# A change to a kernel

A Trainium2 kernel in raw Bass. Each change is traced through the code before it is run; then its result is given, and at the end why.

## The inputs

From the reference program:

~~~python
kernel_name = 'mk_cond_resid_d2_seqx_r4_1578d0'
~~~

The reference program's inputs, by name, type and shape:

~~~text
x: float32 [8, 256, 1024]
condB_coeff: float32 [8]
itok_B_0_23: int32 [8]
mask_Bx4096x4096_ik1: int32 [8, 1024, 1024]
L0_cond_W: float32 [1024, 1024]
L0_cond_b: float32 [1024]
L1_cond_W: float32 [1024, 1024]
L1_cond_b: float32 [1024]
L1_cond_lora_As: float32 [32, 1024, 16]
L1_cond_lora_Bs: float32 [32, 16, 1024]
~~~

## The kernel

This version passes the check below.

~~~python
from contextlib import ExitStack
import concourse.bass as bass
from concourse import mybir
ALU = mybir.AluOpType
ACT = mybir.ActivationFunctionType
F32 = mybir.dt.float32
F32R = mybir.dt.float32r
I32 = mybir.dt.int32
P = 128
BANK = 512
RING = 4
SCALING = 2.0
def cond_residual_two_layers(nc, x, coeff, slot_ids, mask, w0, b0, w1, b1, lora_a, lora_b, out):
    NB, T, D = x.shape
    SLOTS, _, R = lora_a.shape
    KT = D // P
    ST = T // P
    NH = D // BANK
    PAIR = BANK // T
    XG = KT // PAIR
    NG = 3
    EDGES = (0, 352, 696, R + D)
    WG = 2 * KT
    W1C = 2 * NH
    LR = 4 * R
    KS = LR + 2
    assert PAIR == 2 and ST == 2 and NH == 2 and XG == 4 and LR == 64
    with ExitStack() as ctx:
        def sb(name, shape, dt):
            return ctx.enter_context(nc.sbuf_tensor(name, shape, dt))
        def sem(name):
            return ctx.enter_context(nc.semaphore(name))
        ident = sb("ident", [P, P], F32)
        coeff_all = sb("coeff_all", [P, NB], F32)
        coeff_pairs = sb("coeff_pairs", [P, NB, 2], F32)
        coeff_now = sb("coeff_now", [P, 2], F32)
        ids = sb("ids", [1, NB], I32)
        b0_rows = sb("b0_rows", [KT, P], F32)
        b0_cols = sb("b0_cols", [P, KT], F32)
        w_stage = sb("w_stage", [P, 2, 2 * D], F32)
        w0_t = sb("w0_t", [P, KT, D], F32)
        w1_hi = sb("w1_hi", [P, KT, R + D], F32R)
        w1_lo = sb("w1_lo", [P, KT, R + D], F32R)
        masks = sb("masks", [P, RING, D], I32)
        sums = masks[:].bitcast(F32)
        wc_hi = sb("wc_hi", [P, RING, D], F32R)
        wc_lo = sb("wc_lo", [P, RING, D], F32R)
        x_rows = sb("x_rows", [P, ST, D], F32)
        x_hi = sb("x_hi", [P, KT, T], F32R)
        x_lo = sb("x_lo", [P, KT, T], F32R)
        y_hi = sb("y_hi", [P, KT, T], F32R)
        y_lo = sb("y_lo", [P, KT, T], F32R)
        a_raw = sb("a_raw", [P, KT, R], F32)
        b_raw = sb("b_raw", [P, D], F32)
        b_stack = sb("b_stack", [P, D], F32R)
        h_rows = sb("h_rows", [P, ST, KS], F32R)
        h_stack = sb("h_stack", [KS, T], F32R)
        z_rows = sb("z_rows", [P, ST, D], F32)
        y_ps = [ctx.enter_context(nc.psum_tensor(f"y_ps{j}", [P, BANK], F32)) for j in range(XG)]
        z_ps = [ctx.enter_context(nc.psum_tensor(f"z_ps{j}", [P, BANK], F32)) for j in range(NG)]
        t_ps = ctx.enter_context(nc.psum_tensor("t_ps", [P, BANK], F32))
        consts_in = sem("consts_in")
        ids_in = sem("ids_in")
        b1_in = sem("b1_in")
        x_part_in = [sem(f"x_part_in{g}") for g in range(XG)]
        x_in = sem("x_in")
        w0_in = [sem(f"w0_in{k}") for k in range(KT)]
        w1_in = [sem(f"w1_in{c}") for c in range(W1C)]
        mask_in = [sem(f"mask_in{j}") for j in range(RING)]
        lora_in = sem("lora_in")
        z_out = [sem(f"z_out{s}") for s in range(ST)]
        ident_zero = sem("ident_zero")
        ident_done = sem("ident_done")
        pairs_done = sem("pairs_done")
        b1_done = sem("b1_done")
        ones_done = sem("ones_done")
        diag_done = sem("diag_done")
        lora_hi_done = sem("lora_hi_done")
        lora_lo_done = sem("lora_lo_done")
        b0_ps = sem("b0_ps")
        b0_done = sem("b0_done")
        wt_ps = sem("wt_ps")
        w0_left = sem("w0_left")
        w0_right = sem("w0_right")
        w1_hi_done = sem("w1_hi_done")
        w1_lo_done = sem("w1_lo_done")
        xt_ps = sem("xt_ps")
        x_hi_done = sem("x_hi_done")
        x_lo_done = sem("x_lo_done")
        coeff_set = sem("coeff_set")
        signed_done = sem("signed_done")
        sum_done = sem("sum_done")
        wc_hi_done = sem("wc_hi_done")
        wc_lo_done = sem("wc_lo_done")
        block_used = sem("block_used")
        y_full = sem("y_full")
        y_hi_done = sem("y_hi_done")
        y_lo_done = sem("y_lo_done")
        h_full = sem("h_full")
        h_hi_done = sem("h_hi_done")
        h_lo_done = sem("h_lo_done")
        ht_ps = sem("ht_ps")
        h_stacked = sem("h_stacked")
        z_full = sem("z_full")
        z_done = sem("z_done")
        x_v = x.rearrange("b (s p) d -> b p s d", p=P)
        mask_v = mask.rearrange("b (k p) o -> b k p o", p=P)
        out_v = out.rearrange("b (s p) n -> b s p n", p=P)
        w0_v = w0.rearrange("(a p) (q c) -> q p a c", p=P, c=P)
        w1_v = w1.rearrange("(h a p) (q c) -> h q p a c", p=P, h=NH, c=BANK)
        la_v = lora_a.rearrange("s (k p) r -> s p k r", p=P)
        stages = [w_stage[:, 0], w_stage[:, 1], z_rows[:].rearrange("p s n -> p (s n)")]
        w0_blocks = [stages[k // 2 % 3][:, k % 2 * D:(k % 2 + 1) * D].rearrange("p (a c) -> p a c", c=P)
                     for k in range(KT)]
        w1_chunks = [stages[(c + 1) % 3].rearrange("p (a c) -> p a c", c=BANK) for c in range(W1C)]
        def need(eng, s, n):
            if not (isinstance(n, int) and n <= 0):
                eng.wait_ge(s, n)
        def weight_bank(j):
            if j < WG:
                return z_ps[j % 2]
            return (z_ps + [t_ps])[j % 4] if j < WG + KT else y_ps[j % 4]
        def x_bank(b, g):
            if isinstance(b, int) and b == 0:
                return (t_ps, z_ps[2])[g % 2]
            return (t_ps, z_ps[2], t_ps, y_ps[3])[g]
        def block_read(eng, b, k):
            if k < 0:
                b, k = b - 1, k + KT
            if isinstance(b, int) and b < 0:
                return
            if k == KT - 1:
                eng.wait_ge(y_full, XG * b + XG)
            else:
                eng.wait_ge(block_used, (KT - 1) * b + k + 1)
        block = ctx.enter_context(nc.Block())
        @block.sync
        def _(sp):
            def load_x(b):
                need(sp, xt_ps, XG * b)
                sp.dma_start(x_rows[:], x_v[bass.ds(b, 1)].rearrange("a p s d -> (a p) s d")).then_inc(x_in, 16)
            def load_mask(b, k):
                need(sp, wc_lo_done, KT * b + k - RING + 1)
                sp.dma_start(masks[:, k % RING, :],
                             mask_v[bass.ds(b, 1), k].rearrange("a p o -> (a p) o")).then_inc(mask_in[k % RING], 16)
            def load_w0(k):
                need(sp, wt_ps, 2 * (k // 2 * 2 - 4))
                sp.dma_start(w0_blocks[k], w0_v[k]).then_inc(w0_in[k], 16)
            def load_w1(c):
                sp.wait_ge(wt_ps, 4 * (c + 2))
                sp.dma_start(w1_chunks[c], w1_v[c // 2, c % 2]).then_inc(w1_in[c], 16)
            def load_lora(b):
                slot = sp.value_load(ids[0:1, bass.ds(b, 1)], min_val=0, max_val=SLOTS - 1)
                need(sp, lora_lo_done, 2 * b)
                sp.dma_start(a_raw[:], la_v[bass.ds(slot, 1)].rearrange("a p k r -> (a p) k r")).then_inc(lora_in, 16)
                for j in range(4):
                    sp.dma_start(b_raw[j * R:(j + 1) * R, :],
                                 lora_b[bass.ds(slot, 1)].rearrange("a r o -> (a r) o")).then_inc(lora_in, 16)
            XC = D // XG
            for g in range(XG):
                sp.dma_start(x_rows[:, :, g * XC:(g + 1) * XC],
                             x_v[0][:, :, g * XC:(g + 1) * XC]).then_inc(x_part_in[g], 16)
                load_w0(g)
                load_mask(0, g)
            load_w0(4)
            load_mask(0, 4)
            load_w0(5)
            load_w0(6)
            sp.wait_ge(ids_in, 16)
            load_lora(0)
            load_mask(0, 5)
            load_w0(7)
            load_w1(0)
            load_mask(0, 6)
            load_mask(0, 7)
            load_w1(1)
            load_mask(1, 0)
            load_x(1)
            load_w1(2)
            load_mask(1, 1)
            load_w1(3)
            for k in range(2, KT):
                load_mask(1, k)
            with sp.Fori(1, NB - 1) as b:
                load_lora(b)
                load_x(b + 1)
                for k in range(KT):
                    load_mask(b + 1, k)
            load_lora(NB - 1)
        @block.gpsimd
        def _(pool):
            pool.memset(ident[:], 0.0).then_inc(ident_zero, 1)
            pool.wait_ge(ident_zero, 1)
            pool.affine_select(out=ident[:], in_=ident[:], compare_op=ALU.not_equal, fill=1.0, base=0,
                               pattern=[[-1, P]], channel_multiplier=1).then_inc(ident_done, 1)
            pool.wait_ge(consts_in, 32)
            pool.tensor_scalar(coeff_pairs[:, :, 0], coeff_all[:], 2.0, None, ALU.mult).then_inc(pairs_done, 1)
            pool.tensor_scalar(coeff_pairs[:, :, 1], coeff_all[:], -1.0, None, ALU.mult).then_inc(pairs_done, 1)
            pool.wait_ge(ident_done, 1)
            for k in range(KT):
                pool.wait_ge(w0_in[k], 16)
                blk = w0_blocks[k][:, k, :]
                pool.tensor_tensor(blk, blk, ident[:], ALU.add).then_inc(diag_done, 1)
            pool.wait_ge(diag_done, KT)
            pool.wait_ge(b1_in, 32)
            pool.tensor_copy(b_stack[LR:KS, :], b_raw[LR:KS, :]).then_inc(b1_done, 1)
            pool.wait_ge(b1_done, 1)
            pool.tensor_tensor(b_stack[LR:KS, :], b_raw[LR:KS, :], b_stack[LR:KS, :].bitcast(F32),
                               ALU.subtract).then_inc(b1_done, 1)
            pool.wait_ge(b1_done, 2)
            pool.tensor_copy(b_stack[LR:LR + 1, :], b_raw[LR:LR + 1, :]).then_inc(b1_done, 1)
            pool.wait_ge(b1_done, 3)
            def raise_w1(c):
                pool.wait_ge(w1_in[c], 16)
                for n in range(4):
                    blk = w1_chunks[c][:, n, n * P:(n + 1) * P]
                    pool.tensor_tensor(blk, blk, ident[:], ALU.add).then_inc(diag_done, 1)
            def lora_low(b):
                pool.wait_ge(lora_hi_done, 2 * (b + 1))
                pool.tensor_tensor(w1_lo[:, :, 0:R], a_raw[:], w1_hi[:, :, 0:R].bitcast(F32),
                                   ALU.subtract).then_inc(lora_lo_done, 1)
                pool.wait_ge(lora_lo_done, 2 * b + 1)
                pool.tensor_tensor(b_stack[2 * R:LR, :], b_raw[2 * R:LR, :],
                                   b_stack[2 * R:LR, :].bitcast(F32), ALU.subtract).then_inc(lora_lo_done, 1)
            raise_w1(0)
            lora_low(0)
            pool.wait_ge(lora_lo_done, 2)
            raise_w1(3)
            pool.wait_ge(diag_done, KT + 8)
            with pool.Fori(1, NB) as b:
                lora_low(b)
        @block.tensor
        def _(pe):
            def weight_group(j):
                if j < WG:
                    k, h = divmod(j, 2)
                    src = [w0_blocks[k][:, 4 * h + n, :] for n in range(4)]
                    if h == 0:
                        pe.wait_ge(w0_in[k], 16)
                        pe.wait_ge(diag_done, k + 1)
                else:
                    c, g = divmod(j - WG, 4)
                    src = [w1_chunks[c][:, n, g * P:(g + 1) * P] for n in range(4)]
                    if g == 0:
                        pe.wait_ge(w1_in[c], 16)
                        pe.wait_ge(diag_done, KT + (4, 4, 4, 8)[c])
                bank = weight_bank(j)
                if j < WG + 2:
                    need(pe, (w0_left, w0_right)[j % 2], j // 2)
                elif j < WG + 4:
                    pe.wait_ge(x_lo_done, XG)
                elif WG + KT <= j < WG + KT + 4:
                    pe.wait_ge(y_lo_done, PAIR * (j - WG - KT + 1))
                else:
                    pe.wait_ge(w1_lo_done, j - WG - 3)
                for n in range(4):
                    ins = pe.transpose(bank[:, n * P:(n + 1) * P], src[n], ident[:])
                ins.then_inc(wt_ps, 1)
            def x_group(b, g, first=False):
                if isinstance(b, int) and b == 0:
                    pe.wait_ge(x_part_in[g], 16)
                elif g == 0:
                    pe.wait_ge(x_in, 16 * b)
                if first:
                    if b == 0:
                        need(pe, x_lo_done, g - 1)
                    else:
                        pe.wait_ge(w1_lo_done, (8, 7, 8, 16)[g])
                if g == 1 and not (first and b == 0):
                    need(pe, z_done, NG * ST * (b - 1))
                if g == 2 and not (first and b == 0):
                    pe.wait_ge(x_lo_done, XG * b + 1)
                bank = x_bank(b, g)
                for n in range(PAIR):
                    for s in range(ST):
                        ins = pe.transpose(bank[:, n * T + s * P:n * T + (s + 1) * P],
                                           x_rows[:, s, (PAIR * g + n) * P:(PAIR * g + n + 1) * P], ident[:])
                ins.then_inc(xt_ps, 1)
            def layer0_block(b, k):
                if isinstance(b, int) and b == 0 and k % PAIR == 0:
                    pe.wait_ge(x_lo_done, k // PAIR + 1)
                elif k == 0:
                    pe.wait_ge(x_lo_done, XG * (b + 1))
                if k == 0:
                    need(pe, y_lo_done, KT * b)
                pe.wait_ge(wc_lo_done, KT * b + k + 1)
                for o in range(KT):
                    acc = y_ps[o // PAIR][:, (o % PAIR) * T:(o % PAIR + 1) * T]
                    for n, (w, xs) in enumerate(((wc_hi, x_hi), (wc_hi, x_lo), (wc_lo, x_hi))):
                        ins = pe.matmul(acc, w[:, k % RING, o * P:(o + 1) * P], xs[:, k, :],
                                        start=(k == 0 and o % PAIR == 0 and n == 0),
                                        stop=(k == KT - 1 and n == 2), skip_group_check=True)
                    if k == KT - 1 and o % PAIR == PAIR - 1:
                        ins.then_inc(y_full, 1)
                if k < KT - 1:
                    ins.then_inc(block_used, 1)
            def layer1_group(b, s, g, ks=range(KT), first=False, last=False):
                if ks[0] == 0:
                    need(pe, z_done, NG * (ST * b + s - 1) + g + 1)
                    if g == 2 and s == 0 and not last:
                        pe.wait_ge(x_lo_done, XG * (b + 1) + 2)
                    if s == 0 and g == 0:
                        pe.wait_ge(lora_lo_done, 2 * (b + 1))
                    if first and s == 0:
                        pe.wait_ge(w1_lo_done, (KT, 2 * KT, 2 * KT)[g])
                for k in ks:
                    if s == 0 and g == 0:
                        pe.wait_ge(y_lo_done, KT * b + k + 1)
                    for n, (ys, w) in enumerate(((y_hi, w1_hi), (y_hi, w1_lo), (y_lo, w1_hi))):
                        ins = pe.matmul(z_ps[g][:, 0:EDGES[g + 1] - EDGES[g]], ys[:, k, s * P:(s + 1) * P],
                                        w[:, k, EDGES[g]:EDGES[g + 1]],
                                        start=(k == 0 and n == 0), stop=(g == 0 and k == KT - 1 and n == 2),
                                        skip_group_check=True)
                if g == 0 and ks[-1] == KT - 1:
                    ins.then_inc(h_full, 1)
            def turn_h(b, s):
                if isinstance(b, int) and b == 0 and s == 0:
                    pe.wait_ge(ones_done, 1)
                pe.wait_ge(h_hi_done, 2 * (ST * b + s + 1))
                pe.wait_ge(h_lo_done, 2 * (ST * b + s + 1))
                pe.transpose(y_ps[s][0:KS, 0:P], h_rows[:, s, :].bitcast(F32), ident[:]).then_inc(ht_ps, 1)
            def close_group(b, s, g):
                lo = R if g == 0 else 0
                if isinstance(b, int) and b == 0 and s == 0 and g == 0:
                    pe.wait_ge(b1_done, 3)
                if g == 0:
                    pe.wait_ge(h_stacked, ST * b + s + 1)
                pe.matmul(z_ps[g][:, lo:EDGES[g + 1] - EDGES[g]], h_stack[0:KS, s * P:(s + 1) * P],
                          b_stack[0:KS, EDGES[g] + lo - R:EDGES[g + 1] - R],
                          start=False, stop=True, skip_group_check=True).then_inc(z_full, 1)
            def batch(b, first=False, last=False):
                for k in range(KT):
                    layer0_block(b, k)
                    if first:
                        if k == 0:
                            x_group(0, 3, True)
                        for j in (range(2 * k + 6, 2 * k + 8) if k < 5 else range(4 * k - 4, 4 * k) if k < 7 else ()):
                            weight_group(j)
                if not last:
                    x_group(b + 1, 0, first)
                    x_group(b + 1, 1, first)
                layer1_group(b, 0, 0, range(KT // 2), first, last)
                if first:
                    for j in range(24, 28):
                        weight_group(j)
                layer1_group(b, 0, 0, range(KT // 2, KT), first, last)
                if first:
                    for j in range(28, 32):
                        weight_group(j)
                for s in range(ST):
                    if s > 0:
                        layer1_group(b, s, 0, last=last)
                    layer1_group(b, s, 1, range(KT // 2), first, last)
                    turn_h(b, s)
                    layer1_group(b, s, 1, range(KT // 2, KT), first, last)
                    if not last:
                        x_group(b + 1, 2 + s, first)
                    close_group(b, s, 0)
                    close_group(b, s, 1)
                    layer1_group(b, s, 2, range(KT), first, last)
                    close_group(b, s, 2)
            pe.wait_ge(ident_done, 1)
            for g in range(2):
                x_group(0, g, True)
                weight_group(2 * g)
                weight_group(2 * g + 1)
            pe.wait_ge(consts_in, 32)
            pe.transpose(y_ps[0][:, 0:KT], b0_rows[:], ident[0:KT, 0:KT]).then_inc(b0_ps, 1)
            x_group(0, 2, True)
            weight_group(4)
            weight_group(5)
            pe.wait_ge(b0_done, 1)
            batch(0, first=True)
            with pe.Fori(1, NB - 1) as b:
                batch(b)
            batch(NB - 1, last=True)
        @block.scalar
        def _(act):
            def set_coeff(b):
                need(act, signed_done, KT * b)
                act.activation(coeff_now[:], coeff_pairs[:, bass.ds(b, 1), :].rearrange("p a n -> p (a n)"),
                               ACT.Copy).then_inc(coeff_set, 1)
                act.wait_ge(coeff_set, b + 1)
            def signed_mask(b, k):
                act.wait_ge(mask_in[k % RING], 16 * (2 * b + k // RING + 1))
                act.activation(sums[:, k % RING, :], masks[:, k % RING, :], ACT.Identity,
                               bias=coeff_now[:, 1:2], scale=coeff_now[:, 0:1]).then_inc(signed_done, 1)
            def weights_high(b, k):
                act.wait_ge(sum_done, KT * b + k + 1)
                block_read(act, b, k - RING)
                act.activation(wc_hi[:, k % RING, :], sums[:, k % RING, :], ACT.Copy).then_inc(wc_hi_done, 1)
            def step(b, k, more=True, first=False):
                if first and k == 0:
                    weights_high(b, k)
                if k < KT - 1:
                    signed_mask(b, k + 1)
                elif more:
                    set_coeff(b + 1)
                    signed_mask(b + 1, 0)
                if not (first and k == 0):
                    weights_high(b, k)
            def x_high(b, g):
                act.wait_ge(xt_ps, XG * b + g + 1)
                act.activation(x_hi[:, PAIR * g:PAIR * (g + 1), :], x_bank(b, g)[:].rearrange(
                    "p (n t) -> p n t", n=PAIR), ACT.Copy).then_inc(x_hi_done, 1)
            def w0_left_copy(k):
                act.wait_ge(wt_ps, 2 * k + 1)
                act.activation(w0_t[:, k, 0:BANK], weight_bank(2 * k)[:], ACT.Copy).then_inc(w0_left, 1)
            def w1_high(j):
                act.wait_ge(wt_ps, j + 1)
                h, k = divmod(j - WG, KT)
                act.activation(w1_hi[:, k, R + h * BANK:R + (h + 1) * BANK], weight_bank(j)[:],
                               ACT.Copy).then_inc(w1_hi_done, 1)
            def y_high(b, g):
                act.wait_ge(y_full, XG * b + g + 1)
                for o in range(PAIR * g, PAIR * (g + 1)):
                    act.activation(y_hi[:, o, :], y_ps[g][:, (o % PAIR) * T:(o % PAIR + 1) * T], ACT.Identity,
                                   bias=b0_cols[:, o:o + 1]).then_inc(y_hi_done, 1)
            def h_high(b, s):
                act.wait_ge(h_full, ST * b + s + 1)
                for n in (0, 2):
                    act.activation(h_rows[:, s, n * R:(n + 1) * R], z_ps[0][:, 0:R], ACT.Copy,
                                   scale=SCALING).then_inc(h_hi_done, 1)
            def h_copy(b, s):
                act.wait_ge(ht_ps, ST * b + s + 1)
                act.activation(h_stack[:, s * P:(s + 1) * P], y_ps[s][0:KS, 0:P], ACT.Copy).then_inc(h_stacked, 1)
            def z_copy(b, s, g):
                act.wait_ge(z_full, NG * (ST * b + s) + g + 1)
                if g == 0:
                    need(act, z_out[s], 16 * b)
                lo = R if g == 0 else 0
                act.activation(z_rows[:, s, EDGES[g] + lo - R:EDGES[g + 1] - R],
                               z_ps[g][:, lo:EDGES[g + 1] - EDGES[g]], ACT.Copy).then_inc(z_done, 1)
            def store(b, s):
                act.wait_ge(z_done, NG * (ST * b + s + 1))
                act.dma_start(out_v[bass.ds(b, 1), s].rearrange("a p n -> (a p) n"),
                              z_rows[:, s, :]).then_inc(z_out[s], 16)
            def lora_high(b):
                act.wait_ge(lora_in, 16 * 5 * (b + 1))
                need(act, z_full, NG * ST * b)
                act.activation(w1_hi[:, :, 0:R], a_raw[:], ACT.Copy).then_inc(lora_hi_done, 1)
                act.activation(b_stack[0:LR, :], b_raw[0:LR, :], ACT.Copy).then_inc(lora_hi_done, 1)
            def batch(b, first=False, last=False):
                for k in range(0 if first else RING, KT):
                    step(b, k, not last and not first, first)
                    if first and k < 2:
                        x_high(0, k + 2)
                    if first and k < KT - 2:
                        w0_left_copy(k + 2)
                    if first and k >= KT - 2:
                        for j in range(4 * k - 8, 4 * k - 4):
                            w1_high(j)
                    if k == RING + 1:
                        lora_high(b)
                for g in range(XG):
                    y_high(b, g)
                if not last:
                    x_high(b + 1, 0)
                    x_high(b + 1, 1)
                if first:
                    for j in range(24, 28):
                        w1_high(j)
                    set_coeff(b + 1)
                    signed_mask(b + 1, 0)
                else:
                    if not last:
                        step(b + 1, 0)
                h_high(b, 0)
                if first:
                    for j in range(28, 32):
                        w1_high(j)
                    step(b + 1, 0)
                h_copy(b, 0)
                if not last:
                    x_high(b + 1, 2)
                    step(b + 1, 1)
                z_copy(b, 0, 0)
                z_copy(b, 0, 1)
                if not last:
                    step(b + 1, 2)
                z_copy(b, 0, 2)
                store(b, 0)
                h_high(b, 1)
                h_copy(b, 1)
                if not last:
                    x_high(b + 1, 3)
                z_copy(b, 1, 0)
                z_copy(b, 1, 1)
                if not last:
                    step(b + 1, 3)
                z_copy(b, 1, 2)
                store(b, 1)
            act.dma_start(coeff_all[:], coeff.rearrange("(a n) -> a n", a=1).to_broadcast([P, NB])).then_inc(consts_in, 16)
            act.dma_start(b0_rows[:], b0.rearrange("(k p) -> k p", p=P)).then_inc(consts_in, 16)
            act.dma_start(ids[:], slot_ids.rearrange("(a n) -> a n", a=1)).then_inc(ids_in, 16)
            for j in range(2):
                act.dma_start(b_raw[LR + j:LR + j + 1, :], b1.rearrange("(a n) -> a n", a=1)).then_inc(b1_in, 16)
            x_high(0, 0)
            act.wait_ge(pairs_done, 2)
            set_coeff(0)
            signed_mask(0, 0)
            w0_left_copy(0)
            x_high(0, 1)
            w0_left_copy(1)
            act.wait_ge(b0_ps, 1)
            act.activation(b0_cols[:], y_ps[0][:, 0:KT], ACT.Copy).then_inc(b0_done, 1)
            act.wait_ge(b0_done, 1)
            batch(0, first=True)
            with act.Fori(1, NB - 1) as b:
                batch(b)
            batch(NB - 1, last=True)
            for s in range(ST):
                act.wait_ge(z_out[s], 16 * NB)
        @block.vector
        def _(dve):
            def weights_sum(b, k):
                dve.wait_ge(signed_done, KT * b + k + 1)
                if isinstance(b, int) and b == 0:
                    dve.wait_ge(w0_left, k + 1)
                    dve.wait_ge(w0_right, k + 1)
                dve.tensor_tensor(sums[:, k % RING, :], sums[:, k % RING, :], w0_t[:, k, :],
                                  ALU.add).then_inc(sum_done, 1)
            def weights_low(b, k):
                dve.wait_ge(wc_hi_done, KT * b + k + 1)
                dve.wait_ge(sum_done, KT * b + k + 1)
                dve.tensor_tensor(wc_lo[:, k % RING, :], sums[:, k % RING, :],
                                  wc_hi[:, k % RING, :].bitcast(F32), ALU.subtract).then_inc(wc_lo_done, 1)
            def step(b, k, more=True, first=False):
                if first and k == 0:
                    weights_low(b, k)
                if k < KT - 1:
                    weights_sum(b, k + 1)
                elif more:
                    weights_sum(b + 1, 0)
                if not (first and k == 0):
                    weights_low(b, k)
            def w0_right_copy(k):
                dve.wait_ge(wt_ps, 2 * k + 2)
                dve.tensor_copy(w0_t[:, k, BANK:D], weight_bank(2 * k + 1)[:]).then_inc(w0_right, 1)
            def x_low(b, g):
                dve.wait_ge(x_hi_done, XG * b + g + 1)
                dve.tensor_tensor(x_lo[:, PAIR * g:PAIR * (g + 1), :],
                                  x_bank(b, g)[:].rearrange("p (n t) -> p n t", n=PAIR),
                                  x_hi[:, PAIR * g:PAIR * (g + 1), :].bitcast(F32),
                                  ALU.subtract).then_inc(x_lo_done, 1)
            def w1_low(j):
                dve.wait_ge(w1_hi_done, j - WG + 1)
                h, k = divmod(j - WG, KT)
                dve.tensor_tensor(w1_lo[:, k, R + h * BANK:R + (h + 1) * BANK], weight_bank(j)[:],
                                  w1_hi[:, k, R + h * BANK:R + (h + 1) * BANK].bitcast(F32),
                                  ALU.subtract).then_inc(w1_lo_done, 1)
            def y_low(b, g):
                dve.wait_ge(y_hi_done, KT * b + PAIR * (g + 1))
                for o in range(PAIR * g, PAIR * (g + 1)):
                    dve.scalar_tensor_tensor(out=y_lo[:, o, :], in0=y_ps[g][:, (o % PAIR) * T:(o % PAIR + 1) * T],
                                             scalar=b0_cols[:, o:o + 1], in1=y_hi[:, o, :].bitcast(F32),
                                             op0=ALU.add, op1=ALU.subtract).then_inc(y_lo_done, 1)
            def h_low(b, s):
                dve.wait_ge(h_hi_done, 2 * (ST * b + s + 1))
                for n in (1, 3):
                    dve.scalar_tensor_tensor(out=h_rows[:, s, n * R:(n + 1) * R], in0=z_ps[0][:, 0:R], scalar=SCALING,
                                             in1=h_rows[:, s, 0:R].bitcast(F32),
                                             op0=ALU.mult, op1=ALU.subtract).then_inc(h_lo_done, 1)
            def batch(b, first=False, last=False):
                for k in range(0 if first else RING, KT):
                    step(b, k, not last and not first, first)
                    if first and k < 2:
                        x_low(0, k + 2)
                    if first and k < KT - 2:
                        w0_right_copy(k + 2)
                    if first and k >= KT - 2:
                        for j in range(4 * k - 8, 4 * k - 4):
                            w1_low(j)
                for g in range(XG):
                    y_low(b, g)
                if not last:
                    x_low(b + 1, 0)
                    x_low(b + 1, 1)
                if first:
                    for j in range(24, 28):
                        w1_low(j)
                    weights_sum(b + 1, 0)
                elif not last:
                    step(b + 1, 0)
                h_low(b, 0)
                if first:
                    for j in range(28, 32):
                        w1_low(j)
                    step(b + 1, 0)
                if not last:
                    x_low(b + 1, 2)
                    step(b + 1, 1)
                    step(b + 1, 2)
                h_low(b, 1)
                if not last:
                    x_low(b + 1, 3)
                    step(b + 1, 3)
            dve.memset(h_rows[:, :, LR:KS].bitcast(F32), 1.0).then_inc(ones_done, 1)
            x_low(0, 0)
            w0_right_copy(0)
            weights_sum(0, 0)
            x_low(0, 1)
            w0_right_copy(1)
            dve.wait_ge(b0_done, 1)
            batch(0, first=True)
            with dve.Fori(1, NB - 1) as b:
                batch(b)
            batch(NB - 1, last=True)
def kernel(x, condB_coeff, itok_B_0_23, mask_Bx4096x4096_ik1, L0_cond_W, L0_cond_b, L1_cond_W, L1_cond_b,
           L1_cond_lora_As, L1_cond_lora_Bs):
    import numpy as np
    import concourse.bacc as bacc
    from concourse.bass_utils import run_bass_kernel_spmd
    nc = bacc.Bacc("TRN2", target_bir_lowering=False, num_devices=1, dynamic_dma_scratch_size=1024)
    given = {"x": x, "coeff": condB_coeff, "slot_ids": itok_B_0_23, "mask": mask_Bx4096x4096_ik1,
             "w0": L0_cond_W, "b0": L0_cond_b, "w1": L1_cond_W, "b1": L1_cond_b,
             "lora_a": L1_cond_lora_As, "lora_b": L1_cond_lora_Bs}
    arrays, args = {}, []
    for name, a in given.items():
        a = np.ascontiguousarray(a)
        arrays[f"in_{name}"] = a
        args.append(nc.dram_tensor(f"in_{name}", a.shape, mybir.dt.from_np(a.dtype), kind="ExternalInput").ap())
    args.append(nc.dram_tensor("out", arrays["in_x"].shape, F32, kind="ExternalOutput").ap())
    cond_residual_two_layers(nc, *args)
    result = run_bass_kernel_spmd(nc, [arrays], core_ids=[0])
    return result.results[0]["out"]
~~~

## The check

Each version is built for the chip and then run in the instruction-level simulator with its race detector on. The run must end, and the outputs must be finite and agree with the reference within bounds. A version can fail by a data race, a semaphore race, a deadlock, NaN or inf, wrong values, a read of memory that it has not written, or a refusal by the build. The simulator fills memory that was never written with NaN and refuses most reads of bytes that still belong to an earlier tile. The race detector takes semaphore waits and drains, with what follows from them, as order. Queue order serves between TensorE's matmuls and transposes, except in the row-tile case below; on another engine it does not order a compute instruction's write after an earlier compute instruction's read, whatever the distance. It also counts as data races, when nothing orders them, two engines on one PSUM bank and 32-partition quadrant, reads included; two matmuls from different row tiles of one tiling mode into one bank and quadrant; and two Pool instructions in which different Q7 cores both read or both write the same 16 partitions, the cores being counted from each operand's start partition. A wait on an engine's compute instruction covers its earlier compute instructions. Most reads of SBUF or PSUM bytes last written under another tensor's name are refused, padding included.

## Change 1, to the kernel above

~~~diff
--- before.py
+++ after.py
@@ -74,6 +74,7 @@
         pairs_done = sem("pairs_done")
         b1_done = sem("b1_done")
         ones_done = sem("ones_done")
+        table_used = sem("table_used")
         diag_done = sem("diag_done")
         lora_hi_done = sem("lora_hi_done")
         lora_lo_done = sem("lora_lo_done")
@@ -157,29 +158,20 @@
                     sp.dma_start(b_raw[j * R:(j + 1) * R, :],
                                  lora_b[bass.ds(slot, 1)].rearrange("a r o -> (a r) o")).then_inc(lora_in, 16)
             XC = D // XG
-            for g in range(XG):
-                sp.dma_start(x_rows[:, :, g * XC:(g + 1) * XC],
-                             x_v[0][:, :, g * XC:(g + 1) * XC]).then_inc(x_part_in[g], 16)
-                load_w0(g)
-                load_mask(0, g)
-            load_w0(4)
-            load_mask(0, 4)
-            load_w0(5)
-            load_w0(6)
+            for k in range(KT):
+                if k % PAIR == 0:
+                    g = k // PAIR
+                    sp.dma_start(x_rows[:, :, g * XC:(g + 1) * XC],
+                                 x_v[0][:, :, g * XC:(g + 1) * XC]).then_inc(x_part_in[g], 16)
+                load_w0(k)
+                load_mask(0, k)
             sp.wait_ge(ids_in, 16)
             load_lora(0)
-            load_mask(0, 5)
-            load_w0(7)
-            load_w1(0)
-            load_mask(0, 6)
-            load_mask(0, 7)
-            load_w1(1)
+            for c in range(W1C):
+                load_w1(c)
             load_mask(1, 0)
             load_x(1)
-            load_w1(2)
-            load_mask(1, 1)
-            load_w1(3)
-            for k in range(2, KT):
+            for k in range(1, KT):
                 load_mask(1, k)
             with sp.Fori(1, NB - 1) as b:
                 load_lora(b)
@@ -193,23 +185,15 @@
             pool.wait_ge(ident_zero, 1)
             pool.affine_select(out=ident[:], in_=ident[:], compare_op=ALU.not_equal, fill=1.0, base=0,
                                pattern=[[-1, P]], channel_multiplier=1).then_inc(ident_done, 1)
-            pool.wait_ge(consts_in, 32)
-            pool.tensor_scalar(coeff_pairs[:, :, 0], coeff_all[:], 2.0, None, ALU.mult).then_inc(pairs_done, 1)
-            pool.tensor_scalar(coeff_pairs[:, :, 1], coeff_all[:], -1.0, None, ALU.mult).then_inc(pairs_done, 1)
             pool.wait_ge(ident_done, 1)
             for k in range(KT):
                 pool.wait_ge(w0_in[k], 16)
                 blk = w0_blocks[k][:, k, :]
                 pool.tensor_tensor(blk, blk, ident[:], ALU.add).then_inc(diag_done, 1)
-            pool.wait_ge(diag_done, KT)
-            pool.wait_ge(b1_in, 32)
-            pool.tensor_copy(b_stack[LR:KS, :], b_raw[LR:KS, :]).then_inc(b1_done, 1)
-            pool.wait_ge(b1_done, 1)
-            pool.tensor_tensor(b_stack[LR:KS, :], b_raw[LR:KS, :], b_stack[LR:KS, :].bitcast(F32),
-                               ALU.subtract).then_inc(b1_done, 1)
-            pool.wait_ge(b1_done, 2)
-            pool.tensor_copy(b_stack[LR:LR + 1, :], b_raw[LR:LR + 1, :]).then_inc(b1_done, 1)
-            pool.wait_ge(b1_done, 3)
+                if k == 0:
+                    pool.wait_ge(consts_in, 32)
+                    pool.tensor_scalar(coeff_pairs[:, :, 0], coeff_all[:], 2.0, None, ALU.mult).then_inc(pairs_done, 1)
+                    pool.tensor_scalar(coeff_pairs[:, :, 1], coeff_all[:], -1.0, None, ALU.mult).then_inc(pairs_done, 1)
             def raise_w1(c):
                 pool.wait_ge(w1_in[c], 16)
                 for n in range(4):
@@ -227,6 +211,14 @@
             pool.wait_ge(lora_lo_done, 2)
             raise_w1(3)
             pool.wait_ge(diag_done, KT + 8)
+            pool.wait_ge(b1_in, 32)
+            pool.tensor_copy(b_stack[LR:KS, :], b_raw[LR:KS, :]).then_inc(b1_done, 1)
+            pool.wait_ge(b1_done, 1)
+            pool.tensor_tensor(b_stack[LR:KS, :], b_raw[LR:KS, :], b_stack[LR:KS, :].bitcast(F32),
+                               ALU.subtract).then_inc(b1_done, 1)
+            pool.wait_ge(b1_done, 2)
+            pool.tensor_copy(b_stack[LR:LR + 1, :], b_raw[LR:LR + 1, :]).then_inc(b1_done, 1)
+            pool.wait_ge(b1_done, 3)
             with pool.Fori(1, NB) as b:
                 lora_low(b)
         @block.tensor
@@ -276,21 +268,29 @@
                         ins = pe.transpose(bank[:, n * T + s * P:n * T + (s + 1) * P],
                                            x_rows[:, s, (PAIR * g + n) * P:(PAIR * g + n + 1) * P], ident[:])
                 ins.then_inc(xt_ps, 1)
-            def layer0_block(b, k):
+            def layer0_block(b, k, high_first=False):
                 if isinstance(b, int) and b == 0 and k % PAIR == 0:
                     pe.wait_ge(x_lo_done, k // PAIR + 1)
                 elif k == 0:
                     pe.wait_ge(x_lo_done, XG * (b + 1))
                 if k == 0:
                     need(pe, y_lo_done, KT * b)
-                pe.wait_ge(wc_lo_done, KT * b + k + 1)
-                for o in range(KT):
-                    acc = y_ps[o // PAIR][:, (o % PAIR) * T:(o % PAIR + 1) * T]
-                    for n, (w, xs) in enumerate(((wc_hi, x_hi), (wc_hi, x_lo), (wc_lo, x_hi))):
-                        ins = pe.matmul(acc, w[:, k % RING, o * P:(o + 1) * P], xs[:, k, :],
-                                        start=(k == 0 and o % PAIR == 0 and n == 0),
-                                        stop=(k == KT - 1 and n == 2), skip_group_check=True)
-                    if k == KT - 1 and o % PAIR == PAIR - 1:
+                products = ((wc_hi, x_hi), (wc_hi, x_lo), (wc_lo, x_hi))
+                if high_first:
+                    pe.wait_ge(wc_hi_done, KT * b + k + 1)
+                    order = [(o, n) for n in range(2) for o in range(KT)] + [(o, 2) for o in range(KT)]
+                else:
+                    pe.wait_ge(wc_lo_done, KT * b + k + 1)
+                    order = [(o, n) for o in range(KT) for n in range(3)]
+                for o, n in order:
+                    if high_first and (o, n) == (0, 2):
+                        pe.wait_ge(wc_lo_done, KT * b + k + 1)
+                    w, xs = products[n]
+                    ins = pe.matmul(y_ps[o // PAIR][:, (o % PAIR) * T:(o % PAIR + 1) * T],
+                                    w[:, k % RING, o * P:(o + 1) * P], xs[:, k, :],
+                                    start=(k == 0 and o % PAIR == 0 and n == 0),
+                                    stop=(k == KT - 1 and n == 2), skip_group_check=True)
+                    if k == KT - 1 and o % PAIR == PAIR - 1 and n == 2:
                         ins.then_inc(y_full, 1)
                 if k < KT - 1:
                     ins.then_inc(block_used, 1)
@@ -301,8 +301,8 @@
                         pe.wait_ge(x_lo_done, XG * (b + 1) + 2)
                     if s == 0 and g == 0:
                         pe.wait_ge(lora_lo_done, 2 * (b + 1))
-                    if first and s == 0:
-                        pe.wait_ge(w1_lo_done, (KT, 2 * KT, 2 * KT)[g])
+                if first and s == 0:
+                    pe.wait_ge(w1_lo_done, max((0, KT, KT)[g] + ks[-1] + 1, KT // 2 + 1))
                 for k in ks:
                     if s == 0 and g == 0:
                         pe.wait_ge(y_lo_done, KT * b + k + 1)
@@ -330,21 +330,26 @@
                           start=False, stop=True, skip_group_check=True).then_inc(z_full, 1)
             def batch(b, first=False, last=False):
                 for k in range(KT):
-                    layer0_block(b, k)
-                    if first:
-                        if k == 0:
-                            x_group(0, 3, True)
-                        for j in (range(2 * k + 6, 2 * k + 8) if k < 5 else range(4 * k - 4, 4 * k) if k < 7 else ()):
+                    layer0_block(b, k, first)
+                    if first and k + 2 < KT:
+                        if k % PAIR == 0:
+                            x_group(0, k // PAIR + 1, True)
+                        weight_group(2 * k + 4)
+                        weight_group(2 * k + 5)
+                    elif first:
+                        for j in range(4 * k - 8, 4 * k - 4):
                             weight_group(j)
-                if not last:
-                    x_group(b + 1, 0, first)
-                    x_group(b + 1, 1, first)
+                if not last and not first:
+                    x_group(b + 1, 0)
+                    x_group(b + 1, 1)
                 layer1_group(b, 0, 0, range(KT // 2), first, last)
                 if first:
                     for j in range(24, 28):
                         weight_group(j)
                 layer1_group(b, 0, 0, range(KT // 2, KT), first, last)
                 if first:
+                    x_group(1, 0, True)
+                    x_group(1, 1, True)
                     for j in range(28, 32):
                         weight_group(j)
                 for s in range(ST):
@@ -360,15 +365,13 @@
                     layer1_group(b, s, 2, range(KT), first, last)
                     close_group(b, s, 2)
             pe.wait_ge(ident_done, 1)
-            for g in range(2):
-                x_group(0, g, True)
-                weight_group(2 * g)
-                weight_group(2 * g + 1)
+            x_group(0, 0, True)
+            weight_group(0)
+            weight_group(1)
             pe.wait_ge(consts_in, 32)
             pe.transpose(y_ps[0][:, 0:KT], b0_rows[:], ident[0:KT, 0:KT]).then_inc(b0_ps, 1)
-            x_group(0, 2, True)
-            weight_group(4)
-            weight_group(5)
+            weight_group(2)
+            weight_group(3)
             pe.wait_ge(b0_done, 1)
             batch(0, first=True)
             with pe.Fori(1, NB - 1) as b:
@@ -389,16 +392,13 @@
                 act.wait_ge(sum_done, KT * b + k + 1)
                 block_read(act, b, k - RING)
                 act.activation(wc_hi[:, k % RING, :], sums[:, k % RING, :], ACT.Copy).then_inc(wc_hi_done, 1)
-            def step(b, k, more=True, first=False):
-                if first and k == 0:
-                    weights_high(b, k)
+            def step(b, k, more=True):
                 if k < KT - 1:
                     signed_mask(b, k + 1)
                 elif more:
                     set_coeff(b + 1)
                     signed_mask(b + 1, 0)
-                if not (first and k == 0):
-                    weights_high(b, k)
+                weights_high(b, k)
             def x_high(b, g):
                 act.wait_ge(xt_ps, XG * b + g + 1)
                 act.activation(x_hi[:, PAIR * g:PAIR * (g + 1), :], x_bank(b, g)[:].rearrange(
@@ -441,35 +441,41 @@
                 act.activation(w1_hi[:, :, 0:R], a_raw[:], ACT.Copy).then_inc(lora_hi_done, 1)
                 act.activation(b_stack[0:LR, :], b_raw[0:LR, :], ACT.Copy).then_inc(lora_hi_done, 1)
             def batch(b, first=False, last=False):
-                for k in range(0 if first else RING, KT):
-                    step(b, k, not last and not first, first)
-                    if first and k < 2:
-                        x_high(0, k + 2)
-                    if first and k < KT - 2:
-                        w0_left_copy(k + 2)
-                    if first and k >= KT - 2:
-                        for j in range(4 * k - 8, 4 * k - 4):
-                            w1_high(j)
-                    if k == RING + 1:
-                        lora_high(b)
+                if first:
+                    for k in range(KT):
+                        if k > 0:
+                            if k % PAIR == 0:
+                                x_high(0, k // PAIR)
+                            w0_left_copy(k)
+                            signed_mask(0, k)
+                        weights_high(0, k)
+                        if k == KT - 2:
+                            lora_high(0)
+                    for j in range(16, 20):
+                        w1_high(j)
+                else:
+                    for k in range(RING, KT):
+                        step(b, k, not last)
+                        if k == RING + 1:
+                            lora_high(b)
                 for g in range(XG):
                     y_high(b, g)
-                if not last:
+                if first:
+                    for j in range(20, 28):
+                        w1_high(j)
+                elif not last:
                     x_high(b + 1, 0)
                     x_high(b + 1, 1)
-                if first:
-                    for j in range(24, 28):
-                        w1_high(j)
-                    set_coeff(b + 1)
-                    signed_mask(b + 1, 0)
-                else:
-                    if not last:
-                        step(b + 1, 0)
+                    step(b + 1, 0)
                 h_high(b, 0)
                 if first:
+                    x_high(1, 0)
+                    x_high(1, 1)
                     for j in range(28, 32):
                         w1_high(j)
-                    step(b + 1, 0)
+                    set_coeff(1)
+                    signed_mask(1, 0)
+                    step(1, 0)
                 h_copy(b, 0)
                 if not last:
                     x_high(b + 1, 2)
@@ -495,13 +501,14 @@
             act.dma_start(ids[:], slot_ids.rearrange("(a n) -> a n", a=1)).then_inc(ids_in, 16)
             for j in range(2):
                 act.dma_start(b_raw[LR + j:LR + j + 1, :], b1.rearrange("(a n) -> a n", a=1)).then_inc(b1_in, 16)
+            act.wait_ge(ones_done, 1)
+            act.activation(coeff_now[:], h_rows[:, 0, LR:KS].bitcast(F32), ACT.Identity).then_inc(table_used, 1)
+            act.wait_ge(table_used, 1)
             x_high(0, 0)
             act.wait_ge(pairs_done, 2)
             set_coeff(0)
+            w0_left_copy(0)
             signed_mask(0, 0)
-            w0_left_copy(0)
-            x_high(0, 1)
-            w0_left_copy(1)
             act.wait_ge(b0_ps, 1)
             act.activation(b0_cols[:], y_ps[0][:, 0:KT], ACT.Copy).then_inc(b0_done, 1)
             act.wait_ge(b0_done, 1)
@@ -525,15 +532,12 @@
                 dve.wait_ge(sum_done, KT * b + k + 1)
                 dve.tensor_tensor(wc_lo[:, k % RING, :], sums[:, k % RING, :],
                                   wc_hi[:, k % RING, :].bitcast(F32), ALU.subtract).then_inc(wc_lo_done, 1)
-            def step(b, k, more=True, first=False):
-                if first and k == 0:
-                    weights_low(b, k)
+            def step(b, k, more=True):
                 if k < KT - 1:
                     weights_sum(b, k + 1)
                 elif more:
                     weights_sum(b + 1, 0)
-                if not (first and k == 0):
-                    weights_low(b, k)
+                weights_low(b, k)
             def w0_right_copy(k):
                 dve.wait_ge(wt_ps, 2 * k + 2)
                 dve.tensor_copy(w0_t[:, k, BANK:D], weight_bank(2 * k + 1)[:]).then_inc(w0_right, 1)
@@ -562,31 +566,37 @@
                                              in1=h_rows[:, s, 0:R].bitcast(F32),
                                              op0=ALU.mult, op1=ALU.subtract).then_inc(h_lo_done, 1)
             def batch(b, first=False, last=False):
-                for k in range(0 if first else RING, KT):
-                    step(b, k, not last and not first, first)
-                    if first and k < 2:
-                        x_low(0, k + 2)
-                    if first and k < KT - 2:
-                        w0_right_copy(k + 2)
-                    if first and k >= KT - 2:
-                        for j in range(4 * k - 8, 4 * k - 4):
-                            w1_low(j)
+                if first:
+                    for k in range(KT):
+                        if k + 1 < KT:
+                            if (k + 1) % PAIR == 0:
+                                x_low(0, (k + 1) // PAIR)
+                            w0_right_copy(k + 1)
+                        weights_low(0, k)
+                        if k + 1 < KT:
+                            weights_sum(0, k + 1)
+                    for j in range(16, 20):
+                        w1_low(j)
+                else:
+                    for k in range(RING, KT):
+                        step(b, k, not last)
                 for g in range(XG):
                     y_low(b, g)
-                if not last:
+                if first:
+                    for j in range(20, 28):
+                        w1_low(j)
+                elif not last:
                     x_low(b + 1, 0)
                     x_low(b + 1, 1)
-                if first:
-                    for j in range(24, 28):
-                        w1_low(j)
-                    weights_sum(b + 1, 0)
-                elif not last:
                     step(b + 1, 0)
                 h_low(b, 0)
                 if first:
+                    x_low(1, 0)
+                    x_low(1, 1)
                     for j in range(28, 32):
                         w1_low(j)
-                    step(b + 1, 0)
+                    weights_sum(1, 0)
+                    step(1, 0)
                 if not last:
                     x_low(b + 1, 2)
                     step(b + 1, 1)
@@ -599,8 +609,6 @@
             x_low(0, 0)
             w0_right_copy(0)
             weights_sum(0, 0)
-            x_low(0, 1)
-            w0_right_copy(1)
             dve.wait_ge(b0_done, 1)
             batch(0, first=True)
             with dve.Fori(1, NB - 1) as b:
~~~

### Trace

1. The diff in order.
 - New semaphore `table_used`.
 - SP: `load_w0(k)`/`load_mask(0, k)` alternate for k=0..7, x parts come at even k, then `load_lora(0)`, four `load_w1`, `load_mask(1, 0)`, `load_x(1)`, `load_mask(1, 1..7)`.
 - Pool: the `coeff_pairs` ops move after diagonal block 0; the `b1` ops on `b_stack[64:66]` move after `raise_w1(3)`.
 - PE `layer0_block`: `high_first` order over the `y_ps` banks, waiting `wc_hi_done` first and `wc_lo_done` later.
 - PE `layer1_group`: the `w1_lo_done` threshold becomes per half.
 - PE `batch` and prologue: x groups and weight groups move; `x_group(1, 0..1)` now come between the second half of h and weight groups 28..31.
 - ACT: `step` is simplified; the first batch is rewritten; an Identity into `coeff_now` precedes `x_high(0, 0)`.
 - DVE: the first batch is rewritten to match.

2. SP staging. `load_w0(6)` and `load_w0(7)` wait `wt_ps >= 4`, so groups 0..3 have read stage 0. `load_w1(c)` waits 8, 12, 16, 20, landing in stages 1, 2, 0, 1. Their last readers are groups 4..7, 8..11, 12..15 and 16..19. Each count matches its stage. PE waited on `diag_done` before those transposes, so Pool's writes are covered.

3. Can SP stall the pipeline? `load_mask(0, 4)` needs `wc_lo_done >= 1`, which uses mask 0 and block 0, both issued earlier. `load_mask(0, 7)` needs 4, which uses blocks and masks 0..3. `load_w1(3)` needs group 19, which uses chunk 0, issued before it. `load_mask(1, 0)` needs 5. No cycle.

4. Pool. The `b1` ops use operands starting at partition 64, so their Q7 cores differ from those of the 128-partition ops. Before them stands `pool.wait_ge(diag_done, KT + 8)`, the last of the eight `raise_w1` increments, covering every earlier Pool op. After them stands `b1_done >= 3`. Within `lora_low`, the op starting at partition 32 follows `lora_lo_done >= 2 * b + 1`, and `lora_lo_done >= 2` follows it. PE still waits `b1_done >= 3` in `close_group(0, 0, 0)`. Chunk 3 does not depend on `b1`, so no cycle forms.

5. The new ACT op. Who wrote `h_rows[:, 0, 64:66]`? The DVE memset with `ones_done`, which ACT awaits. The output `[P, 2]` matches `coeff_now`. The later write in `set_coeff(0)` follows `act.wait_ge(table_used, 1)`. Columns 64:66 are never rewritten. Closed.

6. `high_first` matmuls. For k=0 the order is (0,0), (1,0), (2,0), and so on. Start is set at even o with n=0, clearing the bank before odd o writes its own columns. By the Trainium skill's PSUM page, `first_mm` clears only written bits, over the bank and written quadrants. No second start hits a bank once sums exist there. `wc_lo` is first read at (0,2), after `wc_lo_done`. `block_used` sits on (7,2), the last matmul. `y_full` sits on o=1,3,5,7 with n=2, when each bank is complete. Closed.

7. First-batch trips.
 - k=0: PE needs `wc_lo_done` 1. DVE copies right half 1, then does low 0, then sum 1. PE emits x group 1 into `z_ps[2]` and groups 4 and 5, needing `w0_left`/`w0_right` 2.
 - k=1: DVE `x_low(0, 1)` needs ACT `x_high(0, 1)`, which follows high 1, which needs sum 2, already issued in DVE trip 0.
 - k=4: ACT `weights_high(0, 4)` waits `block_used >= 1`. `x_group(0, 3)` waits `x_lo_done >= 2` for `z_ps[2]`.
 - k=6: groups 16..19 wait `w0_left` 8, `w0_right` 8 and `x_lo_done` 4 twice, matching the last users of z0, z1, z2 and t.
 - k=7: groups 20..23 wait `w1_lo_done` 1..4, and DVE does `w1_low(16..19)` before `y_low`. No cycle.

8. `layer1_group(0, 0, 0, 0..3)` writes `z_ps[0]`, last used by group 20. The threshold is max(4, 5) = 5, and `w1_low(20)` is the fifth increment. Columns 0:352 need only h=0, k=0..3. The second half waits 8. Both operands and bank are covered. `x_group(1, 0)` writes `t_ps` with threshold 8 (group 23), and `x_group(1, 1)` writes `z_ps[2]` with threshold 7 (group 22). Both close.

9. Groups 24..27 write `y_ps[0..3]` after `y_lo_done` 2, 4, 6, 8. Groups 28..31 rewrite those banks after `w1_lo_done` 9..12, the counts of `w1_low(24..27)`. Covered. Now `y_ps[0]` holds group 28, and its readers are ACT `w1_high(28)` and DVE `w1_low(28)`, the thirteenth increment.

10. Who next writes `y_ps[0]`? `turn_h(0, 0)`: `pe.transpose(y_ps[s][0:KS, 0:P], ...)`. Just before it comes `layer1_group(b, s, 1, range(KT // 2), first, last)`. The old code there waited `(KT, 2 * KT, 2 * KT)[g]` = 16 for g=1. The new expression gives max(8 + 3 + 1, 5) = 12. That suits the operands: columns 352:696 touch h=0 fully and h=1 for k=0..3. It does not reach 13. Does another wait supply it?

11. The waits in `turn_h(0, 0)` are `ones_done` 1, `h_hi_done` 2 and `h_lo_done` 2. ACT issues `h_high(b, 0)` first, then `x_high(1, 0)`, `x_high(1, 1)`, then `w1_high(28..31)`. DVE issues `h_low(b, 0)`, then `x_low(1, 0)`, `x_low(1, 1)`, then `w1_low(28..31)`. Both h semaphores therefore fire before the reads of group 28 are issued. The `y_lo_done` waits ended at 8, older still. The wait for 16 arrives only in the second half of g=1, after `turn_h`. PE's chain reaches only `w1_low(27)`.

12. The transpose writes partitions 0..65 and columns 0..127 of `y_ps[0]`, overlapping bytes that `w1_high(28)` and `w1_low(28)` read from `weight_bank(28)[:]`. Queue order on PE says nothing about ACT or DVE reads. The Trainium skill's PSUM page also makes two engines in one bank and quadrant a collision. The pair is unordered both as bytes and as bank.

13. Remaining places. `turn_h(0, 1)` writes `y_ps[1]` after PE has waited for 16, so it closes. The g=2 thresholds are 16. `z_rows` as stage 2 is overwritten by `z_copy` only after `z_full`, beyond group 23. `set_coeff(1)` waits `signed_done` 8. `x_high(1, 0)` overwrites `x_hi` after ACT has seen `y_full` 4. These close.

14. Weighing: one fault, in the first batch and present on every schedule as a missing edge: `turn_h(0, 0)` against the two readers of group 28. Timing may also destroy w1 data, but the race detector should meet the missing order first. No cycle or illegal operand was found. The forecast is a data race on the `y_ps[0]` bank.

Verdict before the run: it fails with a data race (chance of passing: 4 in 100).

### Result

The version failed with a data race.

~~~text
PsumBankConflict: PSUM bank conflict (core 0): PE WRITE(y_ps0) and the earlier Activation READ(y_ps0) both use PSUM bank 0, partitions 0-31, and nothing orders them: the earlier instruction is Activation instruction #63 and engine PE is only synchronized with Activation instructions through #60.
Prior Instruction I-1899 : ACT Activation wait:S[wt_ps]>=29 out=[dt.float32r@w1_hi_set+4688:[[8320, 128], [1, 512]]] in=[dt.float32@y_ps0_set:[[512, 128], [1, 512]], 0, 1, 0] func=ActivationFunctionType.Copy  update:S[w1_hi_done]++1
Current Instruction I-801 :  PE Matmult wait:S[h_lo_done]>=2 out=[dt.float32@y_ps0_set:[[512, 66], [1, 128]]] in=[dt.float32@ident_set:[[128, 128], [1, 128]], dt.float32@h_rows_set:[[132, 128], [1, 66]]] start_tensor_calc=True stop_tensor_calc=True is_transpose=True tile_size=(128, 128) tile_position=(0, 0)  update:S[ht_ps]++1
~~~

## Trying a fix

Steps 10 to 12 found this fault. Activation #63 is `w1_high(28)` (`wt_ps` at least 29), three past #60, the second `h_high(0, 0)` copy; PE I-801 is `turn_h(0, 0)`. The repair is a wait for `w1_lo_done` 13, local to that transpose.

~~~diff
--- before.py
+++ after.py
@@ -317,4 +317,5 @@
                 if isinstance(b, int) and b == 0 and s == 0:
                     pe.wait_ge(ones_done, 1)
+                    pe.wait_ge(w1_lo_done, KT + KT // 2 + 1)
                 pe.wait_ge(h_hi_done, 2 * (ST * b + s + 1))
                 pe.wait_ge(h_lo_done, 2 * (ST * b + s + 1))
~~~

Count 13 belongs to `w1_low(28)`, which itself waits for `w1_hi_done` 13, so one wait orders both readers of `y_ps[0]` before the transpose. Group 28 and `x_group(1, 1)` are issued earlier on PE, and neither reader needs `turn_h`, so no cycle forms. `turn_h(0, 1)` and `x_group(1, 3)` already follow 16. A second fault hidden behind the first is the remaining risk; the other first-batch counts close. Chance of passing: 92 in 100.

The patched version passed the check.

The run confirms that ordering `turn_h(0, 0)` after `w1_low(28)`, and through it after `w1_high(28)`, removes the fault, and no second one shows under this check; the patched version was not run on a chip. The patch cures the fault. It adds one wait before that one transpose, and every reordering of the change stays. The printed lines show no other place to mend.

## Why change 1 failed

The deciding rule is the check's, and the Trainium skill's PSUM page has it too: two engines may not touch one bank and quadrant unordered. Before the change, the `2 * KT` wait ahead of the first half of g=1 protected `y_ps[0]` as well as the operands. On a chip such a collision raises an error and can corrupt reads, and the transpose can overwrite weights not yet copied; whether its timing would let them meet was not tested.

The trace in hindsight. Steps 10 to 12 decided it: the lowered threshold, the h waits that come too early, and the shared bank. The message names the ACT read; the DVE read is equally unordered in the code but was not reported. Step 10 has one false detail: "columns 352:696 touch h=0 fully". With R = 16 they cover weight columns 336 to 679, so 176 of the 512 h=0 columns, and this half reads them for k=0..3 alone; the count of 12 is unaffected. Step 11 says too much in one sentence: nothing makes `h_lo_done` fire before ACT issues `w1_high(28)`. The finding needs only that neither h semaphore covers the reads of group 28. The patched version keeps the thresholds and the reorderings, so they raise no second fault under this check.

To carry over. When the threshold of a wait is lowered, list every later access that relied on the old value, PSUM banks included, whatever instruction the wait stood before. Check that the new value, or another wait, still covers the accesses that each of them must follow.
